# A change to a kernel

A Trainium2 kernel in raw Bass. Each change is traced through the code before it is run; then its result is given, and at the end why.

## The inputs

The reference program's inputs, by name, type and shape:

~~~text
L0_attn_hidden_states: float32 [4, 256, 512]
L0_attn_q_a_w: float32 [512, 192]
L0_attn_q_a_norm_w: float32 [192]
L0_attn_q_b_w: float32 [192, 6144]
L0_attn_kv_a_w: float32 [512, 128]
L0_attn_kv_a_norm_w: float32 [64]
L0_attn_kv_b_w: float32 [64, 8192]
L0_attn_o_w: float32 [4096, 512]
L0_attn_idx_wq_w: float32 [512, 2048]
L0_attn_idx_wk_w: float32 [512, 128]
L0_attn_idx_weights_w: float32 [512, 16]
L0_ffn_lora_A: float32 [8, 16, 512]
L0_ffn_lora_B: float32 [8, 512, 16]
L0_ffn_W: float32 [512, 512]
L0_ffn_bias: float32 [512]
L0_ffn_lora_weights: float32 [8]
L1_attn_freqs_cos: float32 [1, 64]
L1_attn_freqs_sin: float32 [1, 64]
L1_attn_wq: float32 [4096, 512]
L1_attn_wk: float32 [1024, 512]
L1_attn_wv: float32 [1024, 512]
L1_attn_wo: float32 [512, 4096]
L1_attn_k_cache: float32 [128, 32, 8, 128]
L1_attn_v_cache: float32 [128, 32, 8, 128]
L1_attn_block_idx: int32 [16]
L1_ffn_w1: float32 [1376, 512]
L1_ffn_w2: float32 [1376, 512]
L1_ffn_w3: float32 [512, 1376]
~~~

## The kernel

This version passes the check below. Parts that the changes do not touch are left out, as marked.

~~~python
from contextlib import ExitStack
import numpy as np
import concourse.bass as bass
from concourse import mybir
F32 = mybir.dt.float32
F32R = mybir.dt.float32r
BF16 = mybir.dt.bfloat16
FP16 = mybir.dt.float16
I32 = mybir.dt.int32
ALU = mybir.AluOpType
ACT = mybir.ActivationFunctionType
AX_X = mybir.AxisListType.X
# ... lines 13 to 15 left out
B, S = 4, 256
# ... lines 17 to 22 left out
IDX_H, IDX_D, TOPK = 16, 128, 128
SCALE0 = float(NOPE + ROPE) ** -0.5
THETA = 10000.0
PROJ = Q_RANK + KV_RANK + ROPE + IDX_D + IDX_H
G0 = 4
NG0 = H0 // G0
# ... lines 29 to 31 left out
NKV, HD, REP = 8, 128, 4
# ... lines 33 to 40 left out
FHP = FC * P
QB = 64
NF4 = np.array([-1.0, -0.6961928009986877, -0.5250730514526367, -0.39491748809814453, -0.28444138169288635,
                -0.18477343022823334, -0.09105003625154495, 0.0, 0.07958029955625534, 0.16093020141124725,
                0.24611230194568634, 0.33791524171829224, 0.44070982933044434, 0.5626170039176941,
                0.7229568362236023, 1.0], np.float32)
NF4_BOUNDS = (NF4[:-1] + NF4[1:]) * np.float32(0.5)
# ... lines 48 to 54 stand in the diff
class Chip:
    pass
def passes(pe, out, pairs, start=True, stop=True):
    n = len(pairs)
    for i, (w, x) in enumerate(pairs):
        last = pe.matmul(out, w, x, start=start and i == 0, stop=stop and i == n - 1)
    return last
# ... lines 62 to 77 left out
def at_least(eng, sem, value):
    if not isinstance(value, int) or value > 0:
        eng.wait_ge(sem, value)
# ... lines 81 to 119 left out
    def vector(self, dve, after=lambda t: None, summed=False):
# ... lines 121 to 165 left out
def setup(c):
    nc = c.nc
    with ExitStack() as ctx:
# ... lines 169 to 173 left out
        with nc.Block() as block:
# ... lines 175 to 187 left out
            def _(pool):
# ... lines 189 to 194 left out
                c.dequant.pool_tables(pool)
            @block.vector
            def _(dve):
                dve.wait_ge(ident_made, 2)
                c.dequant.vector_tables(dve)
# ... lines 200 to 232 left out
class Dequant:
    STEPS = len(NF4_STEPS)
    PARTS = 3
    W = D
    PLANES = PARTS * STEPS
    RING = 5
    def __init__(self, c, ctx):
# ... lines 240 to 243 left out
        self.v = sb("v", [P, self.PARTS, self.W])
# ... lines 245 to 247 left out
        self.amax, self.factor = sb("amax", [P, nb]), sb("factor", [P, self.PARTS, nb])
        self.safe, self.inv = sb("safe", [P, nb]), sb("inv", [P, nb])
        self.loaded = [sem(f"loaded{p}") for p in range(self.PARTS)]
        self.prepared, self.v_ready = sem("prepared"), sem("v_ready")
# ... lines 252 to 266 left out
class Beside:
    def __init__(self, dq, first, on_act, before_a, banks):
        self.dq, self.first, self.banks = dq, first, banks
        self.on_act = on_act
        n = dq.PLANES
        self.act_upto = [sum(map(on_act, range(k))) for k in range(n + 1)]
# ... lines 273 to 276 left out
    def part(self, i, p):
        return (i + self.first) * self.dq.PARTS + p
# ... lines 279 to 293 left out
    def load(self, act, i, p):
        dq = self.dq
        of, k = (i, 0) if p == 2 else (i + 1, (p + 1) * dq.STEPS)
        act.wait_ge(dq.a_ready, self.a_count(i, k) + 1)
        act.wait_ge(dq.d_ready, self.d_count(i, k) + 1)
        act.dma_start(dq.v[:, p, :], dq.c.ins["nf"][:, bass.ds(self.part(of, p) * dq.W, dq.W)]).then_inc(dq.loaded[p], 16)
    def scalar_planes(self, act, i, planes):
        dq = self.dq
        for k in planes:
            p, s = divmod(k, dq.STEPS)
            if not self.on_act(k):
                continue
            if self.act_upto[k] == self.act_upto[p * dq.STEPS]:
                act.wait_ge(dq.v_ready, self.part(i, p) + 2)
            act.wait_ge(dq.a_used, self.a_count(i, k) + 1)
            dq.c.nc.scalar.activation(dq.plane_a[:, self.a_slot(k), :], dq.v[:, p, :], ACT.Sign,
                                      bias=dq.sides[:, s:s + 1], scale=dq.side[s][0]).then_inc(dq.a_ready, 1)
    def scalar_copy(self, act, i, p):
        dq = self.dq
        act.wait_ge(dq.turned, self.part(i, p) + 2)
        act.wait_ge(dq.stored, self.part(i, p) * 16 + 16)
        dq.c.nc.scalar.activation(dq.turned_w[:, :], dq.c.bank(self.banks[p]), ACT.Copy).then_inc(dq.copied, 1)
    def store(self, act, i, p):
        dq = self.dq
        act.wait_ge(dq.copied, self.part(i, p) + 2)
        act.dma_start(dq.c.wt[bass.ds(self.part(i, p), 1), :, :].rearrange("o p n -> (o p) n"), dq.turned_w[:, :]
                      ).then_inc(dq.stored, 16)
    def scalar_end(self, act, n):
        dq = self.dq
        act.wait_ge(dq.stored, 16 * dq.PARTS * n + 16)
        for p in range(2):
            act.wait_ge(dq.loaded[p], 16 * n + 16)
    def vector_begin(self, dve):
        dq = self.dq
        dve.sem_inc(dq.d_ready, 1)
        dve.sem_inc(dq.v_ready, 1)
        self.prepare(dve, 0, 0)
# ... lines 331 to 334 left out
    def prepare(self, dve, i, p):
        dq, nc = self.dq, self.dq.c.nc
        n = self.part(i, p)
        dve.wait_ge(dq.loaded[p], i * 16 + (self.first * 16 + 16))
        nc.vector.tensor_reduce(dq.amax[:, :], self.blocks(dq.v[:, p, :]), AX_X, ALU.max, apply_absolute_value=True
                                ).then_inc(dq.prepared, 1)
        dve.wait_ge(dq.prepared, n * 4 + 1)
        nc.vector.tensor_scalar(dq.safe[:, :], dq.amax[:, :], 1e-37, None, ALU.max).then_inc(dq.prepared, 1)
        nc.vector.tensor_scalar(dq.factor[:, p, :], dq.amax[:, :], 1.0 / NF_SCALE, None, ALU.mult).then_inc(dq.prepared, 1)
        dve.wait_ge(dq.prepared, n * 4 + 3)
        dve.wait_ge(dq.v_ready, n + 1)
        nc.vector.reciprocal(dq.inv[:, :], dq.safe[:, :]).then_inc(dq.prepared, 1)
    def pool_scale(self, pool, i, p):
        dq = self.dq
        pool.wait_ge(dq.prepared, self.part(i, p) * 4 + 4)
        v = self.blocks(dq.v[:, p, :])
        dq.c.nc.gpsimd.tensor_tensor(v, v, self.wide(dq.inv[:, :]), ALU.mult).then_inc(dq.v_ready, 1)
    def vector_planes(self, dve, i, planes):
        dq = self.dq
        for k in planes:
            p, s = divmod(k, dq.STEPS)
            if self.on_act(k):
                continue
            if k - self.act_upto[k] == p * dq.STEPS - self.act_upto[p * dq.STEPS]:
                dve.wait_ge(dq.v_ready, self.part(i, p) + 2)
            dve.wait_ge(dq.d_used, self.d_count(i, k) + 1)
            dq.c.nc.vector.tensor_scalar(dq.plane_d[:, self.d_slot(k), :], dq.v[:, p, :], float(NF4_BOUNDS[s]), 2.0,
                                         ALU.is_gt, ALU.mult).then_inc(dq.d_ready, 1)
    def vector_scale(self, dve, i, p):
        dq = self.dq
        signs = sum(dq.half[s] for s in range(dq.STEPS) if self.on_act(p * dq.STEPS + s))
        dve.wait_ge(dq.summed, self.part(i, p) + 1)
        dve.wait_ge(dq.turned, self.part(i, p) + 1)
        dq.c.nc.vector.scalar_tensor_tensor(self.blocks(dq.scaled[:, :]), self.blocks(dq.c.bank(self.banks[p])),
                                            float(dq.units[0] * NF_SCALE + signs), self.wide(dq.factor[:, p, :]),
                                            ALU.add, ALU.mult).then_inc(dq.w_ready, 1)
# ... lines 371 to 375 left out
    def tensor_planes(self, pe, i, planes):
        dq = self.dq
        for k in planes:
# ... lines 379 to 382 left out
            if self.on_act(k):
# ... lines 384 to 391 left out
    def tensor_turn(self, pe, i, p):
        dq = self.dq
        pe.wait_ge(dq.w_ready, self.part(i, p) + 1)
        for b in range(KT):
            cols = slice(b * P, (b + 1) * P)
            last = pe.transpose(dq.c.bank(self.banks[p])[:, cols], dq.scaled[:, cols], dq.c.ident[:, :])
            if b == 0:
                last.then_inc(dq.d_used, 1)
        last.then_inc(dq.turned, 1)
def ffn0(c, name, following, beside=None):
# ... lines 402 to 471 left out
class Chunks:
# ... lines 473 to 477 left out
    def load(self, sp, n):
        c, wl = self.c, self.wl
        down_rows = lambda b: c.wt[2 * FC + b // KT, :, b % KT * P:(b % KT + 1) * P]
        sp.dma_start(f32(wl[:, n, 0:2, :]), c.wt[0:2 * FC, :, :].rearrange("(m a) p n -> a p m n", m=2)
                     [n:n + 1, :, :, :].rearrange("o p m n -> (o p) m n")).then_inc(self.loaded[n], 16)
        for q in range(KT):
            to = f32(wl[:, n, 2, q * P:(q + 1) * P])
            block, skew = divmod(q * FH + n * P, P)
            sp.dma_start(to[0:P - skew, :], down_rows(block)[skew:P, :]).then_inc(self.loaded[n], 16)
            if skew:
                sp.dma_start(to[P - skew:P, :], down_rows(block + 1)[0:skew, :]).then_inc(self.loaded[n], 16)
def ffn1(c, name, norm, chunks, sent=0, ahead=None):
    nc = c.nc
    HALF = T // 2
    with ExitStack() as ctx:
# ... lines 493 to 506 left out
        def downs_before(eng, i):
            eng.wait_ge(down, i - i // FC)
            if i % FC == 0:
                eng.wait_ge(summed, 4 * (i // FC))
        with nc.Block() as block:
            @block.sync
            def _(sp):
                for n in range(sent, FC):
                    chunks.load(sp, n)
# ... lines 516 to 602 left out
            def _(dve):
                def w_low(n):
                    dve.wait_ge(w_hi, n + 1)
                    nc.vector.tensor_tensor(wl[:, n, :, :], f32(wl[:, n, :, :]), f32(wh[:, n, :, :]), ALU.subtract
                                            ).then_inc(w_lo, 1)
# ... lines 608 to 617 left out
                def adds(half):
                    for t in range(4):
                        x = c.X[:, 4 * half + t, :].rearrange("p (t q e) -> p t e q", t=2, e=2)
                        dve.wait_ge(summed, 4 * half + t + 1)
                        nc.vector.tensor_tensor(x, accs[t].rearrange("p (t e q) -> p t e q", t=2, e=2), x, ALU.add
                                                ).then_inc(added, 1)
                norm.vector(dve, lambda t: w_low((t - 3) // 2) if t in (3, 5) else None, summed=True)
                for i in range(CH):
                    hidden(i)
                    if i + EARLY < FC:
                        w_low(i + EARLY)
                    if i == FC:
                        adds(0)
# ... lines 631 to 644 left out
                adds(1)
# ... lines 646 to 649 left out
def latents(c, norm, spare):
    nc = c.nc
    with ExitStack() as ctx:
# ... lines 653 to 662 left out
        turned_part, u_ready, u_turned, u_hi, u_lo = sem("part"), sem("u"), sem("u_turned"), sem("u_hi"), sem("u_lo")
        v_base, v_hi, iw_done, k_full = sem("v"), sem("v_hi"), sem("iw"), sem("k_full")
        KV0, KP0, IK0, IW0 = Q_RANK, Q_RANK + KV_RANK, Q_RANK + KV_RANK + ROPE, PROJ - IDX_H
        with nc.Block() as block:
# ... lines 667 to 738 left out
            def _(dve):
# ... lines 740 to 752 left out
                nc.vector.tensor_scalar(c.IW[:, :, :], pj[:, :, IW0:PROJ], float(IDX_H) ** -0.5, float(IDX_D) ** -0.5,
# ... lines 754 to 796 left out
        self.same, self.score, self.work = (spare.place(f"ix_{n}", at, [P, B, S]) for n, at in
                                            (("same", 0), ("score", 2 * T), ("work", 3 * T)))
# ... lines 799 to 804 left out
        score, work, same, max8 = self.score, self.work, self.same, self.max8
# ... lines 806 to 822 left out
class Opening:
# ... lines 824 to 828 left out
    def load(self, sp, g):
        sp.dma_start(self.raw[:, :], self.c.ins["group0"][g:g + 1, :, :].rearrange("o p n -> (o p) n")
                     ).then_inc(self.loaded, 16)
    def sync(self, sp):
        sp.dma_start(self.cosq[64:128, :], self.c.ins["query_cos"]).then_inc(self.tables, 16)
        sp.dma_start(self.sinq[64:128, :], self.c.ins["query_sin"]).then_inc(self.tables, 16)
        self.load(sp, 0)
def indexer(c, topk, opening):
    nc = c.nc
    with ExitStack() as ctx:
# ... lines 839 to 841 left out
        wh, wl = sb("wh", [P, 2, KT, IDX_D], F32R), sb("wl", [P, 2, KT, IDX_D], F32R)
        qh, ql = sb("qh", [P, 2, B * P], F32R), sb("ql", [P, 2, B * P], F32R)
        relu = sb("relu", [P, 2, B, S])
        score, work, base, masked = topk.score, topk.work, topk.base, topk.masked
        loaded = [sem("loaded0"), sem("loaded1")]
        w_hi, w_lo, q_done, q_hi, q_lo = ( sem("w_hi"), sem("w_lo"), sem("q"), sem("q_hi"),
                                                  sem("q_lo"))
# ... lines 849 to 855 stand in the diff
        planes_at = lambda slot: range(edges[slot], edges[slot + 1])
        with nc.Block() as block:
            @block.sync
            def _(sp):
                def load(n, par, nth, *_):
                    sp.wait_ge(w_lo, n + 1)
                    sp.dma_start(raw[:, par, :, :], c.ins["idx_wq"].rearrange("(k p) n -> p k n", p=P)
                                 [:, :, bass.ds(n * IDX_D, IDX_D)]).then_inc(loaded[par], 16)
                heads(sp, load)
                opening.sync(sp)
            @block.gpsimd
            def _(pool):
                pool.sem_inc(w_lo, 2)
                def w_low(n, par):
                    pool.wait_ge(w_hi, n + 1)
                    nc.gpsimd.tensor_tensor(wl[:, par, :, :], raw[:, par, :, :], f32(wh[:, par, :, :]), ALU.subtract
                                            ).then_inc(w_lo, 1)
# ... lines 873 to 879 stand in the diff
                            beside.pool_scale(pool, i + 1, 0)
                w_low(0, 0)
                beside.pool_scale(pool, 0, 0)
                w_low(1, 1)
                nc.gpsimd.memset(c.mask[:, :, :], 0.0).then_inc(masked, 1)
# ... lines 885 to 893 stand in the diff
            @block.tensor
            def _(pe):
                pe.sem_inc(q_done, 2)
                def head(n, par):
                    pe.wait_ge(w_lo, n + 3)
                    pe.wait_ge(q_lo, n + 1)
                    pairs = []
                    for k in range(KT):
                        z = [x[:, k, :].rearrange("p (b s) -> p b s", b=B)[:, :, P:S] for x in (c.ZH, c.ZL)]
                        pairs += three(wh[:, par, k, :], wl[:, par, k, :], *z)
                    passes(pe, c.bank(par), pairs).then_inc(q_done, 1)
                def score_of(n, par):
                    pe.wait_ge(q_lo, n + 3)
                    pe.wait_ge(relued, n + 1)
                    for b in range(B):
                        q = [x[:, par, b * P:(b + 1) * P] for x in (qh, ql)]
                        k = [x[:, b * S:(b + 1) * S] for x in (c.IKH, c.IKL)]
                        out = c.bank(2 + 2 * par + b // 2)[:, (b % 2) * S:(b % 2 + 1) * S]
                        last = passes(pe, out, three(*q, *k))
                    last.then_inc(scored, 1)
                def four(i, last=False):
                    for e in range(4):
# ... lines 916 to 928 stand in the diff
            @block.scalar
            def _(act):
                act.sem_inc(relued, 2)
                def split_w(n, par, nth):
                    act.wait_ge(loaded[par], nth * 16 + 16)
                    act.wait_ge(q_done, n + 1)
                    nc.scalar.activation(wh[:, par, :, :], raw[:, par, :, :], ACT.Copy).then_inc(w_hi, 1)
                def q_high(n, par):
                    act.wait_ge(q_done, n + 3)
                    act.wait_ge(scored, n + 1)
                    nc.scalar.activation(qh[:, par, :], c.bank(par), ACT.Copy).then_inc(q_hi, 1)
                def relu_of(n, par):
                    act.wait_ge(scored, n + 3)
# ... lines 942 to 955 stand in the diff
                        if e:
                            beside.scalar_copy(act, i, e - 1)
                            beside.store(act, i, e - 1)
                        beside.scalar_planes(act, i, planes_at(2 * e + 1))
                        if e in (1, 2):
                            beside.load(act, i, e - 1)
# ... lines 962 to 969 stand in the diff
            @block.vector
            def _(dve):
                dve.sem_inc(q_lo, 2)
                dve.sem_inc(scored, 2)
                dve.sem_inc(summed, 2 * B)
                nc.vector.memset(score[:, :, :], 0.0).then_inc(found_zero := sem("score_zero"), 1)
                dve.wait_ge(found_zero, 1)
                def q_low(n, par):
                    dve.wait_ge(q_hi, n + 1)
                    dve.wait_ge(scored, n + 1)
                    nc.vector.tensor_tensor(ql[:, par, :], c.bank(par), f32(qh[:, par, :]), ALU.subtract).then_inc(q_lo, 1)
                def adds(n, par):
                    dve.wait_ge(relued, n + 3)
                    for b in range(B):
                        dve.wait_ge(summed, n * B + (B + 1 + b))
# ... lines 985 to 1009 stand in the diff
    NU = B * NPR
    NQ = 2 * G0
    HALF = T // 2
    with ExitStack() as ctx:
        sb = lambda n, s, d=F32: ctx.enter_context(nc.sbuf_tensor(f"a0_{n}", s, d))
        sem = lambda n: c.sem(f"a0_{n}")
# ... lines 1016 to 1045 left out
        slot = lambda k: c.bank(k)
        PT0, PT1, PO = c.bank(4), c.bank(5), c.bank(6)
        out_bank = lambda t: c.bank(4 + t % 3)
        absorb_bank = slot(1)
        swapped_bank = c.bank(6)
        EARLY = 3
        pe_rows = slice(64, 128)
# ... lines 1053 to 1059 stand in the diff
        unit_planes = lambda u: range(edges[u], edges[u + 1]) if u < 7 else ()
        place = lambda u: (u % B, u // B)
        def groups(eng, f):
            for g in range(NG0):
                f(g, g == 0)
        with nc.Block() as block:
            @block.sync
            def _(sp):
                for g in range(1, NG0):
# ... lines 1069 to 1071 left out
                    opening.load(sp, g)
            @block.gpsimd
            def _(pool):
# ... lines 1075 to 1109 left out
                    low(NQ - 1)
                def group(g, first):
                    if first:
                        first_queries()
                    for k in range(0 if first else NQ):
                        n, par = g * NQ + k, k % 2
                        wide = sinq[pe_rows, :].unsqueeze(1).broadcast_to([64, 2, S])
# ... lines 1117 to 1123 stand in the diff
                        pool.wait_ge(q_sin, n + 1)
                        pool.wait_ge(q_cos, n + 1)
                        if k == 0:
                            pool.wait_ge(scored, g * NU + 1)
                        at_least(pool, q_lo, n + 3 - NQ)
                        nc.gpsimd.tensor_tensor(qf[pe_rows, k, :], vc[pe_rows, par, :], sw[pe_rows, par, :], ALU.add
                                                ).then_inc(q_full, 1)
# ... lines 1131 to 1135 left out
                        pool.sem_inc(recd_seen, 1)
                        for h in range(2):
                            for t in range(2):
                                x = prob[:, u % 2, h, t, 0:(t + 1) * P]
                                nc.gpsimd.tensor_scalar(x, x, rec[:, u % 2, 2 * h + t:2 * h + t + 1], 1.0,
                                                        ALU.mult, ALU.mult).then_inc(normed, 1)
                    normalise(0)
# ... lines 1143 to 1153 stand in the diff
                pe.sem_inc(absorbed, 1)
                pe.sem_inc(q_prod, 1)
                pe.sem_inc(turned, 2)
                pe.sem_inc(pv_done, 2)
                pe.sem_inc(projected, 1)
                def scores(g, u):
                    (b, pr) = place(u)
# ... lines 1161 to 1214 left out
                def group(g, first):
# ... lines 1216 to 1234 left out
                    for k in range(NQ):
# ... lines 1236 to 1239 left out
                                pe.wait_ge(q_swap, g * NQ + (k - 3))
                            pe.wait_ge(q_plain, g * NQ + (k - 3))
                        toks = slice(half * HALF, (half + 1) * HALF)
                        q1h, q1l, q2h, q2l = c.UH[:, 0, toks], c.UL[:, 0, toks], c.UH[:, 1, toks], c.UL[:, 1, toks]
                        pairs = three(w1h[:, h, :], w1l[:, h, :], q1h, q1l) + [(w2[:, h, :], q2h), (w2[:, h, :], q2l)]
                        passes(pe, slot((k + 2) % 4), pairs).then_inc(q_prod, 1)
                        if first and k:
# ... lines 1247 to 1254 stand in the diff
                    for h in range(G0):
                        rows = slice(64 * (h % 2), 64 * (h % 2) + 64)
                        last = pe.matmul(c.bank(4 + h // 2)[rows, :], kv[:, h, :], ow[:, h, :], start=True, stop=True)
# ... lines 1258 to 1280 stand in the diff
                    output(NG0 - 1, t)
            @block.scalar
            def _(act):
                act.sem_inc(exped, 8)
                act.wait_ge(tables, 32)
                def group(g, first):
                    act.wait_ge(absorbed, g * 2 + 2)
# ... lines 1288 to 1293 left out
                    def q_high(k):
                        act.wait_ge(q_full, g * NQ + (k + 3))
                        act.wait_ge(q_plain, g * NQ + (k + 1))
                        h, half = k // 2, k % 2
                        nc.scalar.activation(late(qh, h, half), rest(k), ACT.Copy).then_inc(q_hi, 1)
# ... lines 1299 to 1301 left out
                        nc.scalar.activation(sw[pe_rows, k % 2, :], swapped_bank[pe_rows, :], ACT.Copy).then_inc(q_swap, 1)
                    for k in range(NQ if first else 0):
                        act.wait_ge(q_prod, k + 2)
                        if k == 0:
                            act.wait_ge(swap_made, 3)
                        nc.scalar.activation(qf[:, k, :], slot((k + 2) % 4), ACT.Copy, scale=scales[:, 0:1]
                                             ).then_inc(q_plain, 1)
# ... lines 1309 to 1314 stand in the diff
                        act.wait_ge(q_prod, g * NQ + (k + 2))
                        if k == 0:
                            act.wait_ge(scored, g * NU + 1)
                        at_least(act, q_lo, g * NQ + (k + 3 - NQ))
                        nc.scalar.activation(qf[0:64, k, :], slot((k + 2) % 4)[0:64, :], ACT.Copy, scale=SCALE0
# ... lines 1320 to 1329 stand in the diff
                    nc.scalar.activation(woh[:, :, :].rearrange("p a n -> p (a n)"), c.banks(4, 2), ACT.Copy
                                         ).then_inc(wo_hi, 1)
                    def exps(u):
                        n, s = g * NU + u, u % 2
                        act.wait_ge(maxed, n * 2 + 2)
                        act.wait_ge(turned, n + 1)
                        act.wait_ge(recd, n + 1)
                        for h in range(2):
                            for t in range(2):
                                w = (t + 1) * P
                                nc.scalar.activation(prob[:, s, h, t, 0:w], slot(2 * s + h)[:, t * P:t * P + w], ACT.Exp,
                                                     bias=nmax[:, s, 2 * h + t:2 * h + t + 1],
                                                     accum_out=den[:, s, 2 * h + t:2 * h + t + 1]).then_inc(exped, 1)
                    def o_high(u):
                        n, (b, pr) = g * NU + u, place(u)
                        act.wait_ge(pv_done, n + 3)
# ... lines 1346 to 1365 stand in the diff
                                             ).then_inc(pt_hi, 1)
                        nc.scalar.activation(p1[:, u % 2, :, :].rearrange("p h s -> p (h s)"), PT1[:, 0:2 * P], ACT.Copy
# ... lines 1368 to 1385 stand in the diff
                dve.sem_inc(w_part, 1)
                dve.sem_inc(recd, 2)
                dve.sem_inc(pt_lo, 1)
                dve.sem_inc(o_lo, 2)
                dve.sem_inc(added, 1)
                dve.sem_inc(scored, 1)
# ... lines 1392 to 1395 left out
                def group(g, first):
                    def weights():
                        absw = absorb_bank.rearrange("p (h c n) -> p h c n", h=G0, c=2)
                        dve.wait_ge(w_hi, g * 6 + 6)
                        for part, src in ((slice(0, 64), absw), (slice(64, 128), qpe)):
                            nc.vector.tensor_tensor(w1l[:, :, part], src[:, :, 0, :], f32(w1h[:, :, part]), ALU.subtract
                                                    ).then_inc(raw_read, 1)
                            last = nc.vector.tensor_tensor(w2[64:128, :, part], src[64:128, :, 1, :],
                                                           f32(w2t[64:128, :, part]), ALU.subtract)
                            last.then_inc(w_part, 1)
                        dve.wait_ge(raw_read, g * 2 + 3)
# ... lines 1407 to 1413 stand in the diff
                        for t in range(EARLY):
                            add(g - 1, t)
                    def q_low(k):
                        h, half = k // 2, k % 2
                        dve.wait_ge(q_hi, g * NQ + (k + 1))
                        nc.vector.tensor_tensor(late(ql, h, half), rest(k), f32(late(qh, h, half)), ALU.subtract
                                                ).then_inc(q_lo, 1)
                    for k in range(0 if first else NQ):
# ... lines 1422 to 1424 left out
                        dve.wait_ge(q_prod, n + 2)
                        dve.wait_ge(q_full, n + 1)
                        nc.vector.tensor_tensor(half(vc[pe_rows, par, :]), half(bank[pe_rows, :]),
                                                cosq[pe_rows, :].unsqueeze(1).broadcast_to([64, 2, S]), ALU.mult
                                                ).then_inc(q_cos, 1)
                        nc.vector.stream_shuffle(sw[pe_rows, par, :], bank[pe_rows, :], SWAP16).then_inc(q_swap, 1)
                        if k:
# ... lines 1432 to 1444 stand in the diff
                    def maxes(u):
                        n, s = g * NU + u, u % 2
                        dve.wait_ge(scored, n + 2)
                        dve.wait_ge(exped, n * 4 + 4)
                        for t in range(2):
                            nc.vector.tensor_reduce(nmax[:, s, :].rearrange("p (h t) -> p h t", t=2)[:, :, t],
# ... lines 1451 to 1456 left out
                        nc.vector.tensor_tensor(ol[:, pr, toks], PO[:, 0:S], f32(oh[:, pr, toks]), ALU.subtract
                                                ).then_inc(o_lo, 1)
                    def recip(u):
                        n, s = g * NU + u, u % 2
                        dve.wait_ge(exped, n * 4 + 12)
                        dve.wait_ge(normed, n * 4 - 4) if u >= 2 else None
# ... lines 1463 to 1470 stand in the diff
                        if u + 1 < NU:
# ... lines 1472 to 1493 stand in the diff
                for t in range(TT):
                    add(NG0 - 1, t)
def gather(c, ctx):
    idx = ctx.enter_context(c.nc.sbuf_tensor("ga_idx", [1, NSEL], I32))
    listed, copied = c.sem("ga_listed"), c.sem("ga_copied")
    def copy(sp):
        sp.dma_start(idx[:, :], c.ins["block_idx"].unsqueeze(0)).then_inc(listed, 16)
        sp.wait_ge(listed, 16)
        with sp.Fori(0, NSEL) as i:
# ... lines 1503 to 1573 left out
def attention1(c, w1, following, chunks, sent):
# ... lines 1575 to 1582 left out
    with ExitStack() as ctx:
# ... lines 1584 to 1660 left out
        through = lambda n: n + 1
# ... lines 1662 to 1669 left out
        def walk(eng, step):
# ... lines 1671 to 1679 left out
        with nc.Block() as block:
            @block.sync
            def _(sp):
# ... lines 1683 to 1709 left out
                for n in range(sent):
                    chunks.load(sp, n)
# ... lines 1712 to 1850 left out
            def _(act):
# ... lines 1852 to 1871 left out
                def take(g, h, item, n):
# ... lines 1873 to 1876 left out
                    if kind == "query":
                        head = g.count(REP, a)
# ... lines 1879 to 1899 left out
                def split_w(g, k):
                    act.wait_ge(work_done, through(query_item(g.later(-1), 3, 1)))
                    w1.high(act, g, k)
                def step(g, h, v):
# ... lines 1904 to 1922 left out
                    if h == 2 and v >= 6 and not g.is_(LAST):
                        for k in range(2):
                            split_w(g.later(), 2 * (v - 6) + k)
# ... lines 1926 to 2040 left out
def store(c):
    nc = c.nc
    stored = c.sem("stored")
    with nc.Block() as block:
        @block.sync
        def _(sp):
            sp.dma_start(c.out.rearrange("(t p) n -> p t n", p=P), c.X[:, :, :]).then_inc(stored, 16)
            sp.wait_ge(stored, 16)
def macaron(nc, ins, out):
    c = Chip()
    c.nc, c.ins, c.out = nc, ins, out
    with ExitStack() as whole:
# ... lines 2053 to 2064 left out
        with ExitStack() as ctx:
            c.ident_bf = sb(ctx, "ident_bf", [P, P], BF16)
            with ExitStack() as l0:
                c.dequant = Dequant(c, l0)
# ... lines 2069 to 2073 left out
                c.IW, c.mask = sb(l0, "IW", [P, TT, IDX_H]), sb(l0, "mask", [P, B, P + S], BF16)
                spare = Region(c, l0, 4 * T, "a0_spare")
                topk, opening = TopK(c, l0, spare), Opening(c, l0)
                with ExitStack() as z:
# ... lines 2078 to 2084 left out
                    indexer(c, topk, opening)
                attention0(c, topk, opening, spare)
# ... lines 2087 to 2098 left out
        store(c)
# ... lines 2100 to 2113 left out
    two = lambda x0, x1: rope_order(np.stack([x0, x1], -1).reshape(S, ROPE))
    return two(cos, cos).astype(np.float32), two(-sin, sin).astype(np.float32)
def lay_out(a):
# ... lines 2117 to 2136 left out
    heads = lambda w: w.reshape(NG0, G0, P, -1).transpose(0, 2, 1, 3).reshape(NG0, P, -1)
# ... lines 2138 to 2141 left out
    pe = twice(rope_order(qb[:, :, NOPE:])).reshape(2, P, NG0, G0, ROPE).transpose(2, 1, 3, 0, 4).reshape(NG0, P, -1)
# ... lines 2143 to 2153 left out
    for at, w in ((NF_W1, rows(np_("L1_ffn_w1"))), (NF_W2, rows(np_("L1_ffn_w2"))), (NF_W3, w3)):
# ... lines 2155 to 2168 left out
~~~

## The check

Each version is built for the chip and then run in the instruction-level simulator with its race detector on. The run must end, and the outputs must be finite and agree with the reference within bounds. A version can fail by a data race, a semaphore race, a deadlock, NaN or inf, wrong values, a read of memory that it has not written, or a refusal by the build. The simulator fills memory that was never written with NaN and refuses most reads of bytes that still belong to an earlier tile.

## Change 1, to the kernel above

~~~diff
--- before.py
+++ after.py
@@ -48,7 +48,7 @@
 NF4_STEPS = NF4[1:] - NF4[:-1]
 STEEP = 2.0 ** 60
 NF_W1, NF_W2, NF_W3 = 0, FC * D, 2 * FC * D
-NF_BESIDE = IDX_H // 4
+NF_BESIDE = IDX_H // 4 - 1
 NF_PARTS = 2 * (NF_BESIDE + NG0)
 NF_W = -(-(NF_W3 + 4 * FH) // (NF_PARTS * QB)) * QB
 SWAP16 = [(i + 16) % 32 for i in range(32)]
@@ -849,7 +849,7 @@
         scored, relued, summed = sem("scored"), sem("relu"), sem("summed")
         beside = Beside(c.dequant, 0, lambda k: k % c.dequant.STEPS % 3 == 0, 0, (7, 6, 7))
         def heads(eng, f):
-            with eng.Fori(0, NF_BESIDE) as i:
+            with eng.Fori(0, IDX_H // 4) as i:
                 for e in range(4):
                     f(i * 4 + e, e % 2, i * 2 + e // 2, i, e)
         edges = (0, 8, 15, 23, 30, 38, 45, 45, 45)
@@ -873,7 +873,7 @@
                 def four(i, last=False):
                     for e in range(4):
                         if not (last and e >= 2):
-                            w_low(i * 4 + (e + 2), e % 2)
+                            w_low(i * 4 + (e + 6), e % 2)
                         if e < 2:
                             beside.pool_scale(pool, i, e + 1)
                         elif e == 3:
@@ -885,9 +885,12 @@
                 pool.wait_ge(masked, 1)
                 nc.gpsimd.affine_select(out=c.mask[:, :, 0:P], in_=c.mask[:, :, 0:P], compare_op=ALU.is_ge, fill=NEG,
                                         base=0, pattern=[[0, B], [-1, P]], channel_multiplier=1).then_inc(masked, 1)
+                for e in range(4):
+                    w_low(e + 2, e % 2)
                 with pool.Fori(0, NF_BESIDE - 1) as i:
                     four(i)
                 four(NF_BESIDE - 1, last=True)
+                beside.pool_scale(pool, NF_BESIDE, 1)
                 pool.wait_ge(summed, IDX_H * B + 2 * B)
                 nc.gpsimd.affine_select(out=work[:, :, :], in_=score[:, :, :], compare_op=ALU.is_ge, fill=NEG,
                                         base=P, pattern=[[0, B], [-1, S]], channel_multiplier=1).then_inc(base, 1)
@@ -916,13 +919,16 @@
                         if e:
                             beside.tensor_planes(pe, i, planes_at(2 * e - 1))
                         if not (last and e == 3):
-                            head(i * 4 + (e + 1), 1 - e % 2)
+                            head(i * 4 + (e + 5), 1 - e % 2)
                         if e:
                             beside.tensor_turn(pe, i, e - 1)
                         beside.tensor_planes(pe, i, planes_at(2 * e))
-                        score_of(i * 4 + e, e % 2)
+                        score_of(i * 4 + (e + 4), e % 2)
                 beside.tensor_begin(pe)
                 head(0, 0)
+                for e in range(4):
+                    head(e + 1, 1 - e % 2)
+                    score_of(e, e % 2)
                 with pe.Fori(0, NF_BESIDE - 1) as i:
                     four(i)
                 four(NF_BESIDE - 1, last=True)
@@ -942,14 +948,13 @@
                     act.wait_ge(summed, n * B + 1)
                     nc.scalar.activation(relu[:, par, :, :].rearrange("p b s -> p (b s)"),
                                          c.banks(2 + 2 * par, 2), ACT.Relu).then_inc(relued, 1)
-                def four(i, first=False, last=False):
+                def four(i, last=False):
                     for e in range(4):
-                        n, par = i * 4 + e, e % 2
+                        n, par = i * 4 + (e + 4), e % 2
                         q_high(n, par)
                         if not (last and e >= 2):
-                            split_w(i * 4 + (e + 2), par, i * 2 + (e + 2) // 2)
-                        if not (first and e == 0):
-                            relu_of(n - 1, 1 - par)
+                            split_w(i * 4 + (e + 6), par, i * 2 + (e + 6) // 2)
+                        relu_of(i * 4 + (e + 3), 1 - par)
                         if e == 0:
                             beside.load(act, i, 2)
                         beside.scalar_planes(act, i, planes_at(2 * e))
@@ -962,8 +967,12 @@
                 beside.scalar_begin(act)
                 split_w(0, 0, 0)
                 split_w(1, 1, 0)
-                four(0, first=True)
-                with act.Fori(1, NF_BESIDE - 1) as i:
+                for e in range(4):
+                    q_high(e, e % 2)
+                    split_w(e + 2, e % 2, (e + 2) // 2)
+                    if e:
+                        relu_of(e - 1, 1 - e % 2)
+                with act.Fori(0, NF_BESIDE - 1) as i:
                     four(i)
                 four(NF_BESIDE - 1, last=True)
                 relu_of(IDX_H - 1, 1)
@@ -985,25 +994,28 @@
                         nc.vector.scalar_tensor_tensor(score[:, b, :], relu[:, par, b, :],
                                                        c.IW[:, 2 * b + 1, bass.ds(n, 1)], score[:, b, :],
                                                        ALU.mult, ALU.add).then_inc(summed, 1)
-                def four(i, first=False):
+                def four(i):
                     for e in range(4):
-                        n, par = i * 4 + e, e % 2
+                        n, par = i * 4 + (e + 4), e % 2
                         q_low(n, par)
                         if e:
                             beside.vector_scale(dve, i, e - 1)
                         beside.vector_planes(dve, i, planes_at(2 * e))
-                        if not (first and e == 0):
-                            adds(n - 1, 1 - par)
+                        adds(i * 4 + (e + 3), 1 - par)
                         beside.vector_planes(dve, i, planes_at(2 * e + 1))
                         if e < 2:
                             beside.prepare(dve, i, e + 1)
                         elif e == 3:
                             beside.prepare(dve, i + 1, 0)
                 beside.vector_begin(dve)
-                four(0, first=True)
-                with dve.Fori(1, NF_BESIDE) as i:
+                for e in range(4):
+                    q_low(e, e % 2)
+                    if e:
+                        adds(e - 1, 1 - e % 2)
+                with dve.Fori(0, NF_BESIDE) as i:
                     four(i)
                 adds(IDX_H - 1, 1)
+                beside.prepare(dve, NF_BESIDE, 1)
 def attention0(c, topk, opening, spare):
     nc = c.nc
     NPR = G0 // 2
@@ -1053,7 +1065,7 @@
         rest = lambda k: qf[:, k, :].rearrange("p (b s) -> p b s", b=2)[:, :, P:S]
         late = lambda x, h, half: x[:, h, half * 2 * P:(half + 1) * 2 * P].rearrange("p (b s) -> p b s", b=2)
         on_act = lambda k: k < 14 or (k % 2 == 1 if 15 <= k < 21 else k >= 21 and k % 3 == 0)
-        beside = Beside(c.dequant, NF_BESIDE, on_act, 20 * Dequant.PARTS, (7, 7, 7))
+        beside = Beside(c.dequant, NF_BESIDE, on_act, 15 * Dequant.PARTS, (7, 7, 7))
         product_planes = lambda k: (range(0, 3) if k == 0 else range(2 * k + 1, 2 * k + 3)) if k < 7 else ()
         fill_planes = range(15, 21)
         edges = (21, 24, 27, 30, 34, 38, 42, 45)
@@ -1117,7 +1129,7 @@
                         half = lambda ap: ap.rearrange("p (b s) -> p b s", b=2)
                         if k == 0 and not first:
                             pool.wait_ge(normed, g * NU * 4)
-                            pool.wait_ge(c.dequant.v_ready, beside.part(g - 1, 1) + 2)
+                            pool.wait_ge(c.dequant.v_ready, beside.part(g, 1) + 2)
                         pool.wait_ge(q_swap, n + 1)
                         nc.gpsimd.tensor_tensor(half(sw[pe_rows, par, :]), half(sw[pe_rows, par, :]), wide, ALU.mult
                                                 ).then_inc(q_sin, 1)
@@ -1143,11 +1155,10 @@
                     for u in range(NU):
                         if u + 1 < NU:
                             normalise(u + 1)
-                        if u == 0 and not first:
-                            beside.pool_scale(pool, g - 1, 2)
-                    if not first:
-                        beside.pool_scale(pool, g, 0)
-                    beside.pool_scale(pool, g, 1)
+                        if u == 0:
+                            beside.pool_scale(pool, g, 2)
+                    beside.pool_scale(pool, g + 1, 0)
+                    beside.pool_scale(pool, g + 1, 1)
                 groups(pool, group)
             @block.tensor
             def _(pe):
@@ -1247,8 +1258,8 @@
                             permute(k - 1)
                         if not first and EARLY + k < TT:
                             output(g - 1, EARLY + k)
-                        if not first and k:
-                            beside.tensor_planes(pe, g - 1, product_planes(k - 1))
+                        if k:
+                            beside.tensor_planes(pe, g, product_planes(k - 1))
                     if first:
                         permute(NQ - 1)
                     pe.wait_ge(added, g * TT + 1)
@@ -1258,23 +1269,20 @@
                     last.then_inc(absorbed, 1)
                     if first:
                         pe.wait_ge(topk.compared, 2)
-                    else:
-                        beside.tensor_turn(pe, g - 1, 0)
+                    beside.tensor_turn(pe, g, 0)
                     scores(g, 0)
                     scores(g, 1)
-                    if not first:
-                        beside.tensor_planes(pe, g - 1, fill_planes)
+                    beside.tensor_planes(pe, g, fill_planes)
                     pe.wait_ge(wo_lo, g + 1)
                     for u in range(NU):
                         if u + 2 < NU:
                             scores(g, u + 2)
-                        if u in (3, 7) and not first:
-                            beside.tensor_turn(pe, g - 1, (u + 1) // 4)
+                        if u in (3, 7):
+                            beside.tensor_turn(pe, g, (u + 1) // 4)
                         turn(g, u)
                         if u:
                             weigh(g, u - 1)
-                        if not first:
-                            beside.tensor_planes(pe, g - 1, unit_planes(u))
+                        beside.tensor_planes(pe, g, unit_planes(u))
                     weigh(g, NU - 1)
                 groups(pe, group)
                 for t in range(TT):
@@ -1309,6 +1317,9 @@
                         if k:
                             swapped(k - 1)
                             q_high(k - 1)
+                        else:
+                            beside.load(act, g, 2)
+                        beside.scalar_planes(act, g, product_planes(k) if k < 7 else fill_planes[:2])
                     if first:
                         swapped(NQ - 1)
                     for k in range(0 if first else NQ):
@@ -1320,10 +1331,9 @@
                                              ).then_inc(q_plain, 1)
                         if k:
                             q_high(k - 1)
-                        if not first:
-                            if k == 0:
-                                beside.load(act, g - 1, 2)
-                            beside.scalar_planes(act, g - 1, product_planes(k) if k < 7 else fill_planes[:2])
+                        if k == 0:
+                            beside.load(act, g, 2)
+                        beside.scalar_planes(act, g, product_planes(k) if k < 7 else fill_planes[:2])
                     q_high(NQ - 1)
                     act.wait_ge(absorbed, g * 2 + 3)
                     act.wait_ge(projected, g * TT + 1)
@@ -1346,20 +1356,18 @@
                         if u == 0:
                             act.wait_ge(projected, g * TT + 1)
                         nc.scalar.activation(oh[:, pr, b * S:(b + 1) * S], PO[:, 0:S], ACT.Copy).then_inc(o_hi, 1)
-                    if not first:
-                        beside.scalar_copy(act, g - 1, 0)
-                        beside.scalar_planes(act, g - 1, fill_planes[2:])
-                        beside.store(act, g - 1, 0)
+                    beside.scalar_copy(act, g, 0)
+                    beside.scalar_planes(act, g, fill_planes[2:])
+                    beside.store(act, g, 0)
                     exps(0)
-                    if not first:
-                        beside.scalar_planes(act, g - 1, unit_planes(0))
+                    beside.scalar_planes(act, g, unit_planes(0))
                     exps(1)
                     for u in range(NU):
                         n = g * NU + u
                         if u >= 2:
                             o_high(u - 2)
-                        if u in (3, 7) and not first:
-                            beside.scalar_copy(act, g - 1, (u + 1) // 4)
+                        if u in (3, 7):
+                            beside.scalar_copy(act, g, (u + 1) // 4)
                         act.wait_ge(turned, n + 3)
                         act.wait_ge(pv_done, n + 1)
                         nc.scalar.activation(p0h[:, u % 2, :, :].rearrange("p h s -> p (h s)"), PT0, ACT.Copy
@@ -1368,18 +1376,16 @@
                                              ).then_inc(pt_hi, 1)
                         if u + 2 < NU:
                             exps(u + 2)
-                        if not first:
-                            if u == 3:
-                                beside.store(act, g - 1, 1)
-                            beside.scalar_planes(act, g - 1, unit_planes(u + 1))
-                            if u in (0, 3):
-                                beside.load(act, g - 1, u // 3)
+                        if u == 3:
+                            beside.store(act, g, 1)
+                        beside.scalar_planes(act, g, unit_planes(u + 1))
+                        if u in (0, 3):
+                            beside.load(act, g, u // 3)
                     o_high(NU - 2)
                     o_high(NU - 1)
-                    if not first:
-                        beside.store(act, g - 1, 2)
+                    beside.store(act, g, 2)
                 groups(act, group)
-                beside.scalar_end(act, NF_BESIDE + NG0 - 1)
+                beside.scalar_end(act, NF_BESIDE + NG0)
             @block.vector
             def _(dve):
                 dve.sem_inc(raw_read, 1)
@@ -1407,7 +1413,8 @@
                         dve.wait_ge(w_part, g * 2 + 3)
                         dve.sem_inc(w_lo, 1)
                     if first:
-                        topk.vector(dve, lambda r: weights() if r == 1 else None)
+                        topk.vector(dve, lambda r: weights() if r == 1 else
+                                    beside.vector_planes(dve, g, range(14, 15)) if r == 12 else None)
                     else:
                         weights()
                     if not first:
@@ -1432,13 +1439,11 @@
                             q_low(k - 1)
                         if not first and 1 <= k <= TT - EARLY:
                             add(g - 1, EARLY + k - 1)
-                        if not first:
-                            beside.vector_planes(dve, g - 1, product_planes(k))
-                    if not first:
-                        beside.vector_scale(dve, g - 1, 0)
+                        beside.vector_planes(dve, g, product_planes(k))
+                    beside.vector_scale(dve, g, 0)
                     if not first:
                         q_low(NQ - 1)
-                        beside.vector_planes(dve, g - 1, fill_planes)
+                    beside.vector_planes(dve, g, fill_planes)
                     dve.wait_ge(wo_hi, g + 1)
                     nc.vector.tensor_tensor(wol[:, :, :].rearrange("p a n -> p (a n)"), c.banks(4, 2),
                                             f32(woh[:, :, :]).rearrange("p a n -> p (a n)"), ALU.subtract).then_inc(wo_lo, 1)
@@ -1463,8 +1468,7 @@
                         nc.vector.reciprocal(rec[:, s, :], den[:, s, :]).then_inc(recd, 1)
                     maxes(0)
                     maxes(1)
-                    if not first:
-                        beside.vector_planes(dve, g - 1, unit_planes(0))
+                    beside.vector_planes(dve, g, unit_planes(0))
                     recip(0)
                     for u in range(NU):
                         n, s = g * NU + u, u % 2
@@ -1472,22 +1476,21 @@
                             recip(u + 1)
                         if u >= 2:
                             o_low(u - 2)
-                        if u in (3, 7) and not first:
-                            beside.vector_scale(dve, g - 1, (u + 1) // 4)
+                        if u in (3, 7):
+                            beside.vector_scale(dve, g, (u + 1) // 4)
                         if u + 2 < NU:
                             maxes(u + 2)
                         dve.wait_ge(pt_hi, n * 2 + 2)
                         flat = lambda ap: ap.rearrange("p h s -> p (h s)")
                         nc.vector.tensor_tensor(flat(p0l[:, s, :, :]), PT0, flat(f32(p0h[:, s, :, :])), ALU.subtract
                                                 ).then_inc(pt_lo, 1)
-                        if not first:
-                            beside.vector_planes(dve, g - 1, unit_planes(u + 1))
-                            if u == 0:
-                                beside.prepare(dve, g - 1, 2)
-                            if u == 6:
-                                beside.prepare(dve, g, 0)
+                        beside.vector_planes(dve, g, unit_planes(u + 1))
+                        if u == 0:
+                            beside.prepare(dve, g, 2)
+                        if u == 6:
+                            beside.prepare(dve, g + 1, 0)
                         if u == 7:
-                            beside.prepare(dve, g, 1)
+                            beside.prepare(dve, g + 1, 1)
                     o_low(NU - 2)
                     o_low(NU - 1)
                 groups(dve, group)
~~~

### Trace

1. Hunks in order.
   - `NF_BESIDE` goes from 4 to 3. `NF_PARTS` and `NF_W` follow.
   - Indexer `heads`: the trip count becomes `IDX_H // 4`, so SP still makes 4 trips.
   - Indexer Pool: `w_low` shifts by 4, four calls are peeled, and `pool_scale(NF_BESIDE, 1)` is added (v, inv, `v_ready`).
   - Indexer PE, ACT and DVE: heads 0..3 are peeled and the loop body handles head `i*4+e+4`. DVE gains `prepare(NF_BESIDE, 1)`.
   - Attention `Beside`: `before_a` becomes 15*PARTS.
   - Attention Pool, PE, ACT and DVE: the unit index `g-1` becomes `g` and the `not first` guards go (bank 7, v, plane rings, `turned_w`). In the first group plane 14 is issued from the topk callback at `r == 12`.

2. Unit totals. Before, 4 units ran in the indexer and NG0-1 in attention. Now it is 3 and NG0. `scalar_end` had `NF_BESIDE + NG0 - 1` = NG0+3 and now has `NF_BESIDE + NG0` = NG0+3. Absolute unit: before (g-1)+4 = g+3, now g+3. The prefetch of the last group reaches unit (NG0-1)+1+3 = NG0+3, where before it reached (NG0-1)+4 = NG0+3. So the column offsets into `nf` and the block indices into `wt` are unchanged.
   Does the shape of `nf` shrink through `NF_PARTS`? `H0`, `FH` and the layout are left out. With NG0 = 8 and FC = 11 (33 parts of 512 columns), 24*704 = 16896 and 22*768 = 16896, so that product would not move. How the layout uses it is not shown.

3. Indexer indices, PE: `head(0)`, then peeled head 1..4 and score 0..3. Trip i=0 gives head 5..8 and score 4..7. Last i=2 gives head 13, 14, 15 (e=3 skipped, it would be 16) and score 12..15. ACT: split_w 0, 1, then 2..5, then 6..13, and in the last trip 14, 15. The third argument `i*2+(e+6)//2` equals n//2. `relu_of` covers 0..2 peeled, then 3..14, then 15. DVE: q_low 0..3 then 4..15; adds 0..2, 3..14, 15. Pool: w_low 0, 1, 2..5, 6..13, 14, 15. Every head appears once on each engine, and parities hold because 4 is even.

4. Can the peeled heads deadlock? `head(n)` waits `w_lo >= n+3`, meaning w_low(n). `split_w(n)` waits `q_done >= n+1`, meaning head(n-2). Peeled Pool calls reach w_low(5), which needs split_w(5), issued after q_high(3), which needs head(3). None of these depends on planes. Pool's earlier `pool_scale(0, 0)` needs only `prepare(0, 0)`, which `vector_begin` issues first. In the loop, head e+5 against w_low e+6 keeps the old one-head lead. In trip 0, head(7) at e=2 needs w_low(7), which Pool issues at e=1 before `pool_scale(0, 2)`. Closed.

5. `relu` and bank reuse: DVE still issues adds(n-1) after q_low(n), so adds(n-2) precedes q_low(n) in the strict DVE queue. `scored n+3` follows `q_lo` of head n, so the thin wait `summed >= n*B+1` is covered as the program order requires. The peel keeps that order.

6. New `prepare(3, 1)`, part 10, in the indexer. It waits `loaded[1] >= 3*16+16 = 64`. The loads are unit 0 (in `scalar_begin`, body left out, consistent with `scalar_end`) and `load(i, 1)` for i=0,1,2, four in all = 64. It then waits `prepared >= 41`: parts 0..9 give 40 and its own reduce gives 41. Before writing `inv` it waits `v_ready >= 11`: the initial 1 plus pool_scale of parts 0..9. Pool's last trip issues part 9 at `elif e == 3`, before the new `pool_scale(3, 1)`, which waits for 44. Pool's wait on `summed` follows, and DVE's adds(15) precedes this `prepare`. No cycle. Pool reads `inv` only after the reciprocal's increment, and the next `prepare` writes `inv` only after `v_ready`.

7. Order of parts afterwards: group 0 prepares part 11 (`g,2` at u=0), then 12 (u=6) and 13 (u=7). Pool scales 11, 12, 13 in the same order. `prepare(0, 2)` needs `loaded[2] >= 64`: three indexer loads plus `load(act, 0, 2)` at k=0 make 4*16. `prepare(1, 0)` needs `loaded[0] >= 80`: four plus `load(0, 0)` at u=0. The counts meet exactly. Pool's group wait `part(g, 1) + 2` is the same absolute part as before.

8. Ring counts. Indexer ACT planes per unit: s = 0, 3, 6, 9, 12, five per part, 15 per unit; 3 units give 45 = `15 * PARTS`. DVE planes: 135-45 = 90. Both are multiples of RING 5, and an attention unit has 14+3+8 = 25 on ACT and 20 on DVE. The bodies of `a_count` and `a_slot` are left out, but any count starting from `before_a` continues without a jump.

9. First group, cycle between PE and ACT? PE step k: product k, `permute(k-1)`, then `product_planes(k-1)`. ACT step 0: q_plain(0), load, planes 0..2. PE step 1 needs planes 0..2: available. ACT step k waits `swapped(k-1)`, after PE's permute(k-1), and q_high(k-1) through Pool's first queries. PE then consumes planes 2k-1 and 2k, which ACT issued in step k-1, so PE waits on nothing later. When ACT issues up to plane 2k+2 with k of 2 or more, PE has already passed 2k-2, leaving four outstanding (at k = 1 at most five, planes 0..4, which RING 5 holds), and PE goes on consuming without ACT's new step. Closed.

10. Plane 14 in group 0: PE step 7 consumes 13 (ACT, step 6) and 14 (DVE). DVE's k loop is empty when first, so 14 comes only from `if r == 12`. With TOPK 128 and eight values per `max8` round, 16 rounds reach r = 12; the loop itself is left out. Until then PE stalls in step 7. Does topk need PE step 7? Its visible needs are Pool's `base` and, at r == 1, `weights()`, which waits `w_hi` from ACT's group start. Product 7 and the `w_lo` it needs precede the stall. PE's `topk.compared` wait comes later. No cycle appears.

11. After that: DVE `vector_scale(0, 0)` follows topk and waits `summed >= 10`, met once PE finishes plane 14. It raises `w_ready` to 10. PE's `tensor_turn(0, 0)` waits for exactly that, after the absorbed matmul. ACT's wo_hi precedes `scalar_copy(0, 0)`, so DVE's later `wo_hi` wait does not block it. Fill planes: ACT 15 at step 7 needs `v_ready >= 12`, given by step 6; ACT 17, 19 follow the copy; DVE 16, 18, 20 follow the scale. PE consumes them after scores 0 and 1. Closed.

12. PSUM in group 0: named users are slots 0..3, banks 4..6 and `swapped_bank` 6; the planes use only 7. The indexer's last part on bank 7 is copied by `scalar_copy(2, 2)` at e=3. The wait inside `tensor_planes` is left out; no printed first-group line names bank 7. The Trainium skill's PSUM page asks for guarding by bank, and that is kept between PE, DVE and ACT by `summed`, `w_ready`, `turned` and `copied`.

13. `turned_w`: copies wait `stored >= part*16+16`, and stores run (g,0), (g,1) at u=3, (g,2) at the end, each after its copy. Totals match `16*PARTS*n+16`. DMA completion is counted in full 16s, as the Trainium skill's DMA page requires.

14. Weighing. The riskiest new access is plane 14 in the topk callback, because PE stalls on it; it closes because topk visibly depends only on `base` and `weights()`, both satisfied earlier. The remaining doubt is the unseen `nf` layout and the unseen topk loop. All counts traced agree, so a pass is forecast.

Verdict before the run: it passes the check (chance of passing: 85 in 100).

### Result

The version passed the check. It also gave the right result on a Trainium2 chip.

## Why change 1 passed

A near version failed with a data race:

~~~text
RaceCondition: Serialization hazard (Pool instruction with Q7 core 4 reading SBUF partitions 64-79 then Pool instruction with Q7 core 0 reading SBUF partitions 64-79): the earlier instruction is Pool instruction #130 and engine Pool is only synchronized with Pool instructions through #129 when the current instruction issues; two Q7 cores both reading, or both writing, the same 16 SBUF partitions at the same time can corrupt data and hang the Pool engine (seen on trn2 hardware). Make the Pool engine wait for the earlier instruction's completion before it issues the current one.
Earlier instruction:
[cut]
~~~

From that version to this one:

~~~diff
--- before.py
+++ after.py
@@ -1130,5 +1130,5 @@
                         if k == 0 and not first:
                             pool.wait_ge(normed, g * NU * 4)
-                            pool.wait_ge(c.dequant.v_ready, beside.part(g - 1, 1) + 2)
+                            pool.wait_ge(c.dequant.v_ready, beside.part(g, 1) + 2)
                         pool.wait_ge(q_swap, n + 1)
                         nc.gpsimd.tensor_tensor(half(sw[pe_rows, par, :]), half(sw[pe_rows, par, :]), wide, ALU.mult
~~~

The easiest place to break is the start of each later group on Pool. Each group now ends with `beside.pool_scale(pool, g + 1, 0)` and `(g + 1, 1)`, so on entering group g the last scale is `part(g, 1)`. Its operand `v` starts at partition 0, so Q7 core 4 serves partitions 64-79. The next Pool operation multiplies `sw[pe_rows, ...]`, which starts at 64, so core 0 serves those same partitions.

The rule comes from the message: Pool must wait for the earlier instruction before another core reads the same 16 partitions.

`v_ready` starts at 1 and gains one per part, so `part(g, 1)` complete means `part(g, 1) + 2`. At g = 1 with `NF_BESIDE` 3 that is 15. The near version waited for `part(g - 1, 1) + 2` = 12, three scales short. `normed` and `q_swap` do not cover the last scale. The `prepared` chain covers `(g, 0)`, because its reciprocal waits `v_ready`. That leaves only `(g, 1)`, which is likely #130 and fits "through #129".

The original kernel's `part(g - 1, 1)` with `NF_BESIDE` 4 gave the same number, so lowering the offset made the index edit necessary. The version also ran right on the chip.

The trace in hindsight. The forecast was right. Step 7 carried the real point in one sentence: the Pool wait "is the same absolute part as before". Recounted, it is 3g+10 on both sides. It did not say what the wait protects, two Q7 cores on partitions 64-79. Step 14 named plane 14 as the riskiest access instead. Steps 4, 6, 7, 9 and 11 close the count and cycle questions. Step 2 guessed NG0 = 8 and FC = 11, and step 10 rested on the left-out topk loop. Step 5 leaned on DVE queue order for `relu` reuse. The pass settles those doubts in the simulator, and the chip result was right too.

To carry over. When a shift of the work index renumbers units, recompute every wait that names a unit, including a Pool wait that separates an operation starting at partition 0 from one starting at 64; the count must reach the last scale actually issued before it.
